# Full two-layer GNN kernel with hand-placed semaphores: pipelined edge message phase in split float32r, packed edge counting, and node phase in reused SBUF

A Trainium2 kernel in raw Bass, reviewed for correctness before it was run.

## The reference

~~~python
import numpy as np
import jax
import jax.numpy as jnp
def _softmax(x, axis=-1):
    return jax.nn.softmax(x, axis=axis)
def _gelu(x):
    return jax.nn.gelu(x, approximate=True)
def _silu(x):
    return jax.nn.silu(x)
def _sigmoid(x):
    return jax.nn.sigmoid(x)
def _layernorm(x, axis=-1, eps=1e-05):
    m = jnp.mean(x, axis=axis, keepdims=True)
    v = jnp.var(x, axis=axis, keepdims=True)
    return (x - m) / jnp.sqrt(v + eps)
def _scatter_add(tgt, idx, src, axis=0):
    return tgt.at[idx].add(src)
def _segment_sum(src, seg, n):
    return jax.ops.segment_sum(src, seg, n)
kernel_name = 'mk_gnn_resnorm_d2_gnn_r32_e8f6f0'
def setup_inputs(seed: int=0):
    np.random.seed(seed)
    _w = jnp.asarray
    def _rec_inputs():
        import jax
        import jax.numpy as jnp
        _gk = jax.random.key(seed)
        x = -0.0002928 + 1 * jax.random.normal(jax.random.fold_in(_gk, 1), (512, 256), jnp.float32)
        src = jax.random.randint(jax.random.fold_in(_gk, 2), (16384,), 0, 512, jnp.int32)
        dst = jnp.minimum((512 * jax.random.uniform(jax.random.fold_in(_gk, 3), (16384,)) ** 2.0).astype(jnp.int32), 16383)
        _o = jnp.argsort(dst, stable=True)
        src = src[_o]
        dst = dst[_o]
        edge_attr_512 = -9.86303e-05 + 0.999976 * jax.random.normal(jax.random.fold_in(_gk, 11), (16384, 512), jnp.float32)
        return (x, src, dst, edge_attr_512)
    x, src, dst, edge_attr_512 = _rec_inputs()
    def _L0_gnn_setup():
        import jax, jax.numpy as jnp
        import numpy as np
        N_NODES = 512
        LN_EPS = 1e-05
        SCALE = 30.0
        def _layer_norm(x, g, b):
            mu = jnp.mean(x, axis=-1, keepdims=True)
            var = jnp.mean(jnp.square(x - mu), axis=-1, keepdims=True)
            return (x - mu) * jax.lax.rsqrt(var + LN_EPS) * g + b
        key = jax.random.key(seed)
        ks = jax.random.split(key, 20)
        N, E, H, EIN, D = (512, 16384, 256, 512, 1024)
        def lin(k, fan_in, fan_out):
            k1, k2 = jax.random.split(k)
            lim = 1.0 / np.sqrt(fan_in)
            w = jax.random.uniform(k1, (fan_in, fan_out), jnp.float32, -lim, lim)
            b = jax.random.uniform(k2, (fan_out,), jnp.float32, -lim, lim)
            return (w, b)
        h_V = jax.random.normal(ks[0], (N, H), jnp.float32)
        h_E = jax.random.normal(ks[1], (E, EIN), jnp.float32)
        edge_idx = jax.random.randint(ks[2], (2, E), 0, N, jnp.int64)
        m0_w, m0_b = lin(ks[3], EIN, H)
        m1_w, m1_b = lin(ks[4], H, H)
        m2_w, m2_b = lin(ks[5], H, H)
        d0_w, d0_b = lin(ks[6], H, D)
        d1_w, d1_b = lin(ks[7], D, D)
        d2_w, d2_b = lin(ks[8], D, H)
        ln1_g = jnp.ones((H,), jnp.float32)
        ln1_b = jnp.zeros((H,), jnp.float32)
        ln2_g = jnp.ones((H,), jnp.float32)
        ln2_b = jnp.zeros((H,), jnp.float32)
        return dict(h_V=h_V, h_E=h_E, edge_idx=edge_idx, m0_w=m0_w, m0_b=m0_b, m1_w=m1_w, m1_b=m1_b, m2_w=m2_w, m2_b=m2_b, d0_w=d0_w, d0_b=d0_b, d1_w=d1_w, d1_b=d1_b, d2_w=d2_w, d2_b=d2_b, ln1_g=ln1_g, ln1_b=ln1_b, ln2_g=ln2_g, ln2_b=ln2_b)
    _L0_gnn_all = _L0_gnn_setup()
    _L0_gnn_in = {k: v for k, v in _L0_gnn_all.items() if k in ('m0_w', 'm0_b', 'm1_w', 'm1_b', 'm2_w', 'm2_b', 'd0_w', 'd0_b', 'd1_w', 'd1_b', 'd2_w', 'd2_b', 'ln1_g', 'ln1_b', 'ln2_g', 'ln2_b')}
    del _L0_gnn_all
    def _L1_gnn_setup():
        import jax, jax.numpy as jnp
        import numpy as np
        N_NODES = 3125
        N_EDGES = 9375
        D_MODEL = 256
        N_HEADS = 8
        D_HEAD = D_MODEL // N_HEADS
        def _layernorm(x, w, b, eps=1e-05):
            mu = jnp.mean(x, axis=-1, keepdims=True)
            var = jnp.var(x, axis=-1, keepdims=True)
            return (x - mu) * jax.lax.rsqrt(var + eps) * w + b
        key = jax.random.key(seed)
        ks = jax.random.split(key, 16)
        d, h = (D_MODEL, D_MODEL)
        s = 1.0 / np.sqrt(d)
        inp = {'x': jax.random.normal(ks[0], (N_NODES, d), dtype=jnp.float32), 'edge_index': jax.random.randint(ks[1], (2, N_EDGES), 0, N_NODES, dtype=jnp.int64), 'Wq': jax.random.normal(ks[2], (d, d), dtype=jnp.float32) * s, 'Wk': jax.random.normal(ks[3], (d, d), dtype=jnp.float32) * s, 'Wv': jax.random.normal(ks[4], (d, d), dtype=jnp.float32) * s, 'O_w': jax.random.normal(ks[5], (d, d), dtype=jnp.float32) * s, 'O_b': jnp.zeros((d,), dtype=jnp.float32), 'ln1_w': jnp.ones((d,), dtype=jnp.float32), 'ln1_b': jnp.zeros((d,), dtype=jnp.float32), 'f1_w': jax.random.normal(ks[6], (d, 2 * d), dtype=jnp.float32) * s, 'f1_b': jnp.zeros((2 * d,), dtype=jnp.float32), 'f2_w': jax.random.normal(ks[7], (2 * d, d), dtype=jnp.float32) / np.sqrt(2 * d), 'f2_b': jnp.zeros((d,), dtype=jnp.float32), 'ln2_w': jnp.ones((d,), dtype=jnp.float32), 'ln2_b': jnp.zeros((d,), dtype=jnp.float32), 'gru_w_ih': jax.random.normal(ks[8], (d, 3 * h), dtype=jnp.float32) * s, 'gru_w_hh': jax.random.normal(ks[9], (h, 3 * h), dtype=jnp.float32) * s, 'gru_b_ih': jnp.zeros((3 * h,), dtype=jnp.float32), 'gru_b_hh': jnp.zeros((3 * h,), dtype=jnp.float32)}
        return inp
    _L1_gnn_all = _L1_gnn_setup()
    _L1_gnn_in = {k: v for k, v in _L1_gnn_all.items() if k in ('Wq', 'Wk', 'Wv', 'O_w', 'O_b', 'ln1_w', 'ln1_b', 'f1_w', 'f1_b', 'f2_w', 'f2_b', 'ln2_w', 'ln2_b', 'gru_w_ih', 'gru_w_hh', 'gru_b_ih', 'gru_b_hh')}
    del _L1_gnn_all
    return {'x': x, 'src': src, 'dst': dst, 'edge_attr_512': edge_attr_512, 'L0_gnn_m0_w': _L0_gnn_in['m0_w'], 'L0_gnn_m0_b': _L0_gnn_in['m0_b'], 'L0_gnn_m1_w': _L0_gnn_in['m1_w'], 'L0_gnn_m1_b': _L0_gnn_in['m1_b'], 'L0_gnn_m2_w': _L0_gnn_in['m2_w'], 'L0_gnn_m2_b': _L0_gnn_in['m2_b'], 'L0_gnn_d0_w': _L0_gnn_in['d0_w'], 'L0_gnn_d0_b': _L0_gnn_in['d0_b'], 'L0_gnn_d1_w': _L0_gnn_in['d1_w'], 'L0_gnn_d1_b': _L0_gnn_in['d1_b'], 'L0_gnn_d2_w': _L0_gnn_in['d2_w'], 'L0_gnn_d2_b': _L0_gnn_in['d2_b'], 'L0_gnn_ln1_g': _L0_gnn_in['ln1_g'], 'L0_gnn_ln1_b': _L0_gnn_in['ln1_b'], 'L0_gnn_ln2_g': _L0_gnn_in['ln2_g'], 'L0_gnn_ln2_b': _L0_gnn_in['ln2_b'], 'L1_gnn_Wq': _L1_gnn_in['Wq'], 'L1_gnn_Wk': _L1_gnn_in['Wk'], 'L1_gnn_Wv': _L1_gnn_in['Wv'], 'L1_gnn_O_w': _L1_gnn_in['O_w'], 'L1_gnn_O_b': _L1_gnn_in['O_b'], 'L1_gnn_ln1_w': _L1_gnn_in['ln1_w'], 'L1_gnn_ln1_b': _L1_gnn_in['ln1_b'], 'L1_gnn_f1_w': _L1_gnn_in['f1_w'], 'L1_gnn_f1_b': _L1_gnn_in['f1_b'], 'L1_gnn_f2_w': _L1_gnn_in['f2_w'], 'L1_gnn_f2_b': _L1_gnn_in['f2_b'], 'L1_gnn_ln2_w': _L1_gnn_in['ln2_w'], 'L1_gnn_ln2_b': _L1_gnn_in['ln2_b'], 'L1_gnn_gru_w_ih': _L1_gnn_in['gru_w_ih'], 'L1_gnn_gru_w_hh': _L1_gnn_in['gru_w_hh'], 'L1_gnn_gru_b_ih': _L1_gnn_in['gru_b_ih'], 'L1_gnn_gru_b_hh': _L1_gnn_in['gru_b_hh']}
def reference(x, src, dst, edge_attr_512, L0_gnn_m0_w, L0_gnn_m0_b, L0_gnn_m1_w, L0_gnn_m1_b, L0_gnn_m2_w, L0_gnn_m2_b, L0_gnn_d0_w, L0_gnn_d0_b, L0_gnn_d1_w, L0_gnn_d1_b, L0_gnn_d2_w, L0_gnn_d2_b, L0_gnn_ln1_g, L0_gnn_ln1_b, L0_gnn_ln2_g, L0_gnn_ln2_b, L1_gnn_Wq, L1_gnn_Wk, L1_gnn_Wv, L1_gnn_O_w, L1_gnn_O_b, L1_gnn_ln1_w, L1_gnn_ln1_b, L1_gnn_f1_w, L1_gnn_f1_b, L1_gnn_f2_w, L1_gnn_f2_b, L1_gnn_ln2_w, L1_gnn_ln2_b, L1_gnn_gru_w_ih, L1_gnn_gru_w_hh, L1_gnn_gru_b_ih, L1_gnn_gru_b_hh):
    import jax
    import jax.numpy as jnp
    def _L0_gnn_ref(h_V, h_E, edge_idx, m0_w, m0_b, m1_w, m1_b, m2_w, m2_b, d0_w, d0_b, d1_w, d1_b, d2_w, d2_b, ln1_g, ln1_b, ln2_g, ln2_b):
        import jax, jax.numpy as jnp
        import numpy as np
        N_NODES = 512
        LN_EPS = 1e-05
        SCALE = 30.0
        def _layer_norm(x, g, b):
            mu = jnp.mean(x, axis=-1, keepdims=True)
            var = jnp.mean(jnp.square(x - mu), axis=-1, keepdims=True)
            return (x - mu) * jax.lax.rsqrt(var + LN_EPS) * g + b
        gelu = lambda x: jax.nn.gelu(x, approximate=False)
        src_idx = edge_idx[0]
        m = gelu(h_E @ m0_w + m0_b)
        m = gelu(m @ m1_w + m1_b)
        m = gelu(m @ m2_w + m2_b)
        dh = jax.ops.segment_sum(m, src_idx, num_segments=N_NODES) / SCALE
        h = _layer_norm(h_V + dh, ln1_g, ln1_b)
        d = gelu(h @ d0_w + d0_b)
        d = gelu(d @ d1_w + d1_b)
        d = d @ d2_w + d2_b
        return _layer_norm(h + d, ln2_g, ln2_b)
    def _L1_gnn_ref(x, edge_index, Wq, Wk, Wv, O_w, O_b, ln1_w, ln1_b, f1_w, f1_b, f2_w, f2_b, ln2_w, ln2_b, gru_w_ih, gru_w_hh, gru_b_ih, gru_b_hh):
        import jax, jax.numpy as jnp
        import numpy as np
        N_NODES = 3125
        N_EDGES = 9375
        D_MODEL = 256
        N_HEADS = 8
        D_HEAD = D_MODEL // N_HEADS
        def _layernorm(x, w, b, eps=1e-05):
            mu = jnp.mean(x, axis=-1, keepdims=True)
            var = jnp.var(x, axis=-1, keepdims=True)
            return (x - mu) * jax.lax.rsqrt(var + eps) * w + b
        N = x.shape[0]
        H, D = (N_HEADS, D_HEAD)
        Q = (x @ Wq).reshape(N, H, D)
        K = (x @ Wk).reshape(N, H, D)
        V = (x @ Wv).reshape(N, H, D)
        score = jnp.einsum('nhd,ngd->nhg', Q, K) / np.sqrt(D)
        score = jax.nn.softmax(score, axis=-1)
        x1 = jnp.einsum('nhg,ngd->nhd', score, V).reshape(N, H * D)
        src, dst = (edge_index[0], edge_index[1])
        msg = x1[dst] * x1[src]
        attn_out = jax.ops.segment_sum(msg, dst, num_segments=N)
        h = attn_out @ O_w + O_b
        h = x + h
        h = _layernorm(h, ln1_w, ln1_b)
        ffn = jax.nn.relu(h @ f1_w + f1_b) @ f2_w + f2_b
        h = _layernorm(h + ffn, ln2_w, ln2_b)
        gi = h @ gru_w_ih + gru_b_ih
        gh = h @ gru_w_hh + gru_b_hh
        gi_r, gi_z, gi_n = jnp.split(gi, 3, axis=-1)
        gh_r, gh_z, gh_n = jnp.split(gh, 3, axis=-1)
        r = jax.nn.sigmoid(gi_r + gh_r)
        z = jax.nn.sigmoid(gi_z + gh_z)
        n = jnp.tanh(gi_n + r * gh_n)
        return (1.0 - z) * n + z * h
    edge_index = jnp.stack([src, dst])
    x = _layernorm(x + _L0_gnn_ref(x, edge_attr_512, edge_index, L0_gnn_m0_w, L0_gnn_m0_b, L0_gnn_m1_w, L0_gnn_m1_b, L0_gnn_m2_w, L0_gnn_m2_b, L0_gnn_d0_w, L0_gnn_d0_b, L0_gnn_d1_w, L0_gnn_d1_b, L0_gnn_d2_w, L0_gnn_d2_b, L0_gnn_ln1_g, L0_gnn_ln1_b, L0_gnn_ln2_g, L0_gnn_ln2_b), axis=-1)
    x = _layernorm(x + _L1_gnn_ref(x, edge_index, L1_gnn_Wq, L1_gnn_Wk, L1_gnn_Wv, L1_gnn_O_w, L1_gnn_O_b, L1_gnn_ln1_w, L1_gnn_ln1_b, L1_gnn_f1_w, L1_gnn_f1_b, L1_gnn_f2_w, L1_gnn_f2_b, L1_gnn_ln2_w, L1_gnn_ln2_b, L1_gnn_gru_w_ih, L1_gnn_gru_w_hh, L1_gnn_gru_b_ih, L1_gnn_gru_b_hh), axis=-1)
    return x
_drawn_inputs = setup_inputs
def setup_inputs(seed=0):
    import zlib
    import numpy as np
    out = dict(_drawn_inputs(seed))
    spreads = {'L0_gnn_ln1_g': (1.0, 0.2),
     'L0_gnn_ln1_b': (0.0, 0.1),
     'L0_gnn_ln2_g': (1.0, 0.2),
     'L0_gnn_ln2_b': (0.0, 0.1),
     'L1_gnn_O_b': (0.0, 0.456),
     'L1_gnn_ln1_w': (1.0, 0.2),
     'L1_gnn_ln1_b': (0.0, 0.1),
     'L1_gnn_f1_b': (0.0, 0.1),
     'L1_gnn_f2_b': (0.0, 0.1),
     'L1_gnn_ln2_w': (1.0, 0.2),
     'L1_gnn_ln2_b': (0.0, 0.1),
     'L1_gnn_gru_b_ih': (0.0, 0.1),
     'L1_gnn_gru_b_hh': (0.0, 0.35)}
    factors = {'edge_attr_512': 8.0,
     'L0_gnn_m0_w': 8.0,
     'L0_gnn_m0_b': 64.0,
     'L0_gnn_m1_w': 5.062,
     'L0_gnn_m1_b': 64.0,
     'L0_gnn_m2_w': 4.636,
     'L0_gnn_m2_b': 123.085,
     'L0_gnn_d0_b': 8.0,
     'L0_gnn_d1_b': 8.0,
     'L0_gnn_d2_b': 3.146}
    for name, (base, spread) in spreads.items():
        noise = np.random.default_rng([zlib.crc32(name.encode()), seed]).standard_normal(out[name].shape)
        drawn = base * np.exp(spread * noise) if base else spread * noise
        out[name] = jnp.asarray(drawn.astype(out[name].dtype))
    for name, factor in factors.items():
        out[name] = (out[name] * factor).astype(out[name].dtype)
    return out
~~~

## The kernel

A first version; none has passed the check yet.

The kernel computes both graph layers in one launch. The edge phase pipelines 32 blocks of 512 edges through three GELU layers. Each float32r operand except the one-hot `src_hot` is split into a high and a low part to keep near-fp32 accuracy, and messages are summed per source node with one-hot matmuls. The same pass counts (source, destination) pairs, packing two source halves into one PSUM number and unpacking every four blocks, so the second layer's gather becomes a matmul with the count matrix. The node phase then reuses the edge buffers' SBUF for the dense layers, head attention, feed-forward and GRU.

~~~python
from contextlib import ExitStack
import concourse.bass as bass
from concourse import mybir
F32 = mybir.dt.float32
F32R = mybir.dt.float32r
BF16 = mybir.dt.bfloat16
FP16 = mybir.dt.float16
I32 = mybir.dt.int32
ALU = mybir.AluOpType
ACT = mybir.ActivationFunctionType
AX_X = mybir.AxisListType.X
P = 128
N = 512
H = 256
E = 16384
EIN = 512
D = 1024
HEADS = 8
DH = H // HEADS
BLK = 512
TB = BLK // P
NBLK = E // BLK
KE = EIN // P
KH = H // P
KD = D // P
NC = N // P
LN_EPS = 1e-5
WINDOW = 4
PACK_BITS = 12
RSQRT_SEED = 0x5F3759DF
COLS = {}
_at = 0
for _name, _n in (("m0_b", KH), ("m1_b", KH), ("ln1_g", KH), ("ln1_b", KH), ("d0_b", KD), ("d1_b", KD),
                  ("t_ln1_w", KH), ("t_ln1_b", KH), ("f1_b", 4), ("t_ln2_w", KH), ("t_ln2_b", KH)):
    COLS[_name] = (_at, _n)
    _at += _n
NCOLS = _at
ROWS = {}
_at = 0
for _name, _n in (("ln1_g", H), ("ln1_b", H), ("d2_b", H), ("ln2_g", H), ("ln2_b", H), ("O_b", H),
                  ("t_ln1_w", H), ("t_ln1_b", H), ("f2_b", H), ("t_ln2_w", H), ("t_ln2_b", H),
                  ("b_ih", 3 * H), ("b_hh", 3 * H)):
    ROWS[_name] = (_at, _n)
    _at += _n
NROWS = _at
def gnn_kernel(nc, x_rows_d, edges_d, src_d, dst_d, w0_d, w1_d, w2_d, m2b_d, cols_d, rows_d, d0_d, d1_d, d2_d,
               wqk_d, wv_d, wo_d, f1_d, f2_d, wih_d, whh_d, out_d):
    ctx = ExitStack()
    with ctx:
        mem = [ctx]
        def sb(name, shape, dt=F32):
            return mem[0].enter_context(nc.sbuf_tensor(name, shape, dt))
        def sem(name):
            return ctx.enter_context(nc.semaphore(name))
        x_rows = sb("x_rows", [P, NC, H])
        cols = sb("cols", [P, NCOLS])
        d0_w = sb("d0_w", [P, KH, D])
        d1_w = sb("d1_w", [P, KD, D])
        count = sb("count", [P, NC, N])
        ident = sb("ident", [P, P])
        edge_mem = ExitStack()
        mem[0] = edge_mem
        w_raw = sb("w_raw", [P, (KE + 2 * KH) * H])
        w_hi = sb("w_hi", [P, (KE + 2 * KH) * H], F32R)
        w_lo = sb("w_lo", [P, (KE + 2 * KH) * H], F32R)
        m2b = sb("m2b", [P, 2, H])
        x_raw = sb("x_raw", [P, 2, KE, BLK])
        x_hi = sb("x_hi", [P, 2, KE, BLK], F32R)
        x_lo = sb("x_lo", [P, 2, KE, BLK], F32R)
        m0 = sb("m0", [P, KH, BLK])
        m0_hi = sb("m0_hi", [P, KH, BLK], F32R)
        m0_lo = sb("m0_lo", [P, KH, BLK], F32R)
        m1 = sb("m1", [P, KH, BLK])
        m1_hi = sb("m1_hi", [P, KH, BLK], F32R)
        m1_lo = sb("m1_lo", [P, KH, BLK], F32R)
        m2_in = sb("m2_in", [P, 2, 2 * H])
        m2 = sb("m2", [P, 2, 2 * H])
        m2_hi = sb("m2_hi", [P, 2, 2 * H], F32R)
        m2_lo = sb("m2_lo", [P, 2, 2 * H], F32R)
        src_hot = sb("src_hot", [P, 2, TB, N], F32R)
        dst_hot = sb("dst_hot", [P, 2, TB, N], BF16)
        pack_hot = sb("pack_hot", [P, 2, TB, 2 * P], BF16)
        iota_i = sb("iota_i", [P, N], I32)
        iota = sb("iota", [P, N], FP16)
        src_i = sb("src_i", [P, E // P], I32)
        dst_i = sb("dst_i", [P, E // P], I32)
        src_f = sb("src_f", [P, E // P])
        dst_f = sb("dst_f", [P, E // P])
        src_far = sb("src_far", [P, E // P])
        src_in = sb("src_in", [P, E // P])
        src_unit = sb("src_unit", [P, E // P])
        packed = w_raw[:, 0:2 * N].bitcast(I32).rearrange("p (r n) -> p r n", r=2)
        part = w_raw[:, 2 * N:4 * N].bitcast(I32).rearrange("p (r n) -> p r n", r=2)
        edge_mem.close()
        node_mem = ExitStack()
        mem[0] = node_mem
        d2_w = sb("d2_w", [P, KD, H])
        wqk = sb("wqk", [P, KH, 2 * H])
        wv = sb("wv", [P, KH, H])
        wo = sb("wo", [P, KH, H])
        f1_w = sb("f1_w", [P, KH, 2 * H])
        f2_w = sb("f2_w", [P, 4, H])
        w_ih = sb("w_ih", [P, KH, 3 * H])
        w_hh = sb("w_hh", [P, KH, 3 * H])
        rows = sb("rows", [P, NROWS])
        sum_T = sb("sum_T", [P, KH, N])
        res = sb("res", [P, NC, H])
        hat = sb("hat", [P, NC, H])
        stats = sb("stats", [P, NC, 6])
        mean_var = sb("mean_var", [P, NC, 2])
        var = sb("var", [P, NC])
        half_var = sb("half_var", [P, NC])
        rstd = sb("rstd", [P, NC])
        sq = sb("sq", [P, NC])
        h_rows = sb("h_rows", [P, NC, H])
        skip = sb("skip", [P, NC, H])
        skip2 = sb("skip2", [P, NC, H])
        xp = sb("xp", [P, NC, H])
        act_T = sb("act_T", [P, KH, N])
        d0_T = sb("d0_T", [P, KD, N])
        d1_T = sb("d1_T", [P, KD, N])
        qk_rows = sb("qk_rows", [P, NC, 2 * H])
        v_rows = sb("v_rows", [P, NC, H])
        probs = sb("probs", [P, NC, HEADS, HEADS])
        top = sb("top", [P, NC * HEADS])
        total = sb("total", [P, NC * HEADS])
        x1 = sb("x1", [P, NC, H])
        w_rz = sb("w_rz", [P, KH, 2 * H])
        b_rz = sb("b_rz", [P, 2 * H])
        b_n = sb("b_n", [P, 2 * H])
        rz = d0_T[:, 0:4]
        gn = d0_T[:, 4:8]
        cand = d1_T[:, 0:2].rearrange("p a (b f) -> p (a b) f", b=2)
        f1_T = d1_T[:, 4:8]
        prod = d0_T[:].rearrange("p (b k) n -> p b (k n)", b=2)
        node_mem.close()
        mem[0] = ctx
        ps = ctx.enter_context(nc.psum_tensor("ps", [P, 8, 512], F32))
        SUM, CNT = 4, 6
        def rows2(bank):
            return ps[:, bank:bank + 2, :].rearrange("p b (c f) -> p (b c) f", c=2)
        def col(name, i):
            at, _ = COLS[name]
            return cols[:, at + i:at + i + 1]
        def row(name, lo=0, n=None):
            at, size = ROWS[name]
            return rows[:, at + lo:at + lo + (n or size)]
        def row_all(name):
            return row(name).rearrange("p (a f) -> p a f", a=1).to_broadcast([P, NC, H])
        x_loaded = [sem("x_loaded0"), sem("x_loaded1")]
        w_loaded, m2b_loaded, idx_loaded = sem("w_loaded"), sem("m2b_loaded"), sem("idx_loaded")
        cols_loaded, early_loaded, late_loaded = sem("cols_loaded"), sem("early_loaded"), sem("late_loaded")
        iota_ready, iota_cast = sem("iota_ready"), sem("iota_cast")
        ident_zero, ident_ready = sem("ident_zero"), sem("ident_ready")
        w_hi_done, w_split = sem("w_hi_done"), sem("w_split")
        idx_step = sem("idx_step")
        x_hi_done, x_lo_done = sem("x_hi_done"), sem("x_lo_done")
        l0_done, l1_done, l2_done = sem("l0_done"), sem("l1_done"), sem("l2_done")
        gelu0, gelu1, gelu2 = sem("gelu0"), sem("gelu1"), sem("gelu2")
        lo0_done, lo1_done, lo2_done = sem("lo0_done"), sem("lo1_done"), sem("lo2_done")
        m2_biased = sem("m2_biased")
        hot_ready, tile_summed = sem("hot_ready"), sem("tile_summed")
        count_out, count_step = sem("count_out"), sem("count_step")
        sum_scaled, sum_turned = sem("sum_scaled"), sem("sum_turned")
        hat_ready, hat_turned, act_ready = sem("hat_ready"), sem("hat_turned"), sem("act_ready")
        skip_ready = sem("skip_ready")
        d0_done, d0_gelu, d1_done, d1_gelu, d2_done = (sem(n) for n in ("d0_done", "d0_gelu", "d1_done", "d1_gelu", "d2_done"))
        qkv_done, qkv_out = sem("qkv_done"), sem("qkv_out")
        scores_ready, exp_done = sem("scores_ready"), sem("exp_done")
        x1_ready, gathered = sem("x1_ready"), sem("gathered")
        o_done, f1_done, f1_relu, f2_done = sem("o_done"), sem("f1_done"), sem("f1_relu"), sem("f2_done")
        gru_done, rz_ready, rz_sig = sem("gru_done"), sem("rz_ready"), sem("rz_sig")
        cand_ready, cand_tanh = sem("cand_ready"), sem("cand_tanh")
        out_ready, out_stored = sem("out_ready"), sem("out_stored")
        dve_step = sem("dve_step")
        block = ctx.enter_context(nc.Block())
        def wait(eng, s, value):
            if not isinstance(value, int) or value > 0:
                eng.wait_ge(s, value)
        LEAD = 2
        ROUNDS = (NBLK - LEAD - 2) // WINDOW
        class Iteration:
            def __init__(self, b, rnd=None):
                self.b, self.rnd = b, rnd
                self.phase, self.par = b % WINDOW, b % 2
            def count(self, per_block, more=0):
                fixed = per_block * self.b + more
                return fixed if self.rnd is None else self.rnd * (WINDOW * per_block) + fixed
            def windows(self, per_window, more=0):
                fixed = per_window * (self.b // WINDOW) + more
                return fixed if self.rnd is None else self.rnd * per_window + fixed
            def first(self):
                return self.rnd is None and self.b == 0
            def has(self, back=0):
                return self.rnd is not None or 0 <= self.b - back < NBLK
        def iterations(eng, one):
            for b in range(LEAD):
                one(Iteration(b))
            with eng.Fori(0, ROUNDS) as rnd:
                for j in range(WINDOW):
                    one(Iteration(LEAD + j, rnd))
            for b in range(LEAD + ROUNDS * WINDOW, NBLK + 1):
                one(Iteration(b))
        def bank0(it):
            return 2 * it.par
        def bank1(it):
            return 2 - 2 * it.par
        @block.sync
        def _(sp):
            def load_x(b, par, split):
                wait(sp, x_lo_done, split)
                src = edges_d[b] if isinstance(b, int) else edges_d[bass.ds(b, 1)].rearrange("a p n -> p (a n)")
                sp.dma_start(x_raw[:, par].rearrange("p k e -> p (k e)"), src).then_inc(x_loaded[par], 16)
            sp.dma_start(w_raw[:, 0:KE * H], w0_d).then_inc(w_loaded, 16)
            load_x(0, 0, 0)
            sp.dma_start(w_raw[:, KE * H:(KE + KH) * H], w1_d).then_inc(w_loaded, 16)
            sp.dma_start(w_raw[:, (KE + KH) * H:], w2_d).then_inc(w_loaded, 16)
            load_x(1, 1, 0)
            with sp.Fori(0, (NBLK - 2) // 2) as g:
                for par in range(2):
                    load_x(g * 2 + (2 + par), par, g * 4 + (2 + 2 * par))
            sp.wait_ge(tile_summed, E // P)
            sp.wait_ge(count_step, 1 + 8 * (NBLK // WINDOW))
            sp.dma_start(rows[:], rows_d.to_broadcast([P, NROWS])).then_inc(late_loaded, 16)
            for dst, src in ((d2_w, d2_d), (wqk, wqk_d), (wv, wv_d), (wo, wo_d), (f1_w, f1_d), (f2_w, f2_d),
                             (w_ih, wih_d), (w_hh, whh_d)):
                sp.dma_start(dst[:].rearrange("p a b -> p (a b)"), src).then_inc(late_loaded, 16)
            for c in range(NC):
                sp.wait_ge(out_ready, c + 1)
                sp.dma_start(out_d[c], hat[:, c]).then_inc(out_stored, 16)
            sp.wait_ge(out_stored, 16 * NC)
        LATE = 16 * 9
        @block.gpsimd
        def _(pool):
            pool.iota(iota_i[:], [[1, N]], base=0, channel_multiplier=0).then_inc(iota_ready, 1)
            pool.memset(ident[:], 0.0).then_inc(ident_zero, 1)
            pool.wait_ge(ident_zero, 1)
            pool.affine_select(out=ident[:], in_=ident[:], compare_op=ALU.not_equal, fill=1.0, base=0,
                               pattern=[[-1, P]], channel_multiplier=1).then_inc(ident_ready, 1)
        @block.scalar
        def _(act):
            act.dma_start(src_i[:], src_d).then_inc(idx_loaded, 16)
            act.dma_start(dst_i[:], dst_d).then_inc(idx_loaded, 16)
            act.dma_start(cols[:], cols_d).then_inc(cols_loaded, 16)
            act.dma_start(m2b[:].rearrange("p a f -> p (a f)"), m2b_d.to_broadcast([P, 2 * H])).then_inc(m2b_loaded, 16)
            act.dma_start(x_rows[:].rearrange("p c f -> p (c f)"), x_rows_d).then_inc(early_loaded, 16)
            act.dma_start(d0_w[:].rearrange("p a b -> p (a b)"), d0_d).then_inc(early_loaded, 16)
            act.dma_start(d1_w[:].rearrange("p a b -> p (a b)"), d1_d).then_inc(early_loaded, 16)
            act.wait_ge(cols_loaded, 16)
            def edge(it):
                if it.has(1):
                    for h in range(2):
                        act.wait_ge(m2_biased, it.count(2, h - 1))
                        wait(act, lo2_done, it.count(2, h - 3))
                        nc.scalar.activation(m2[:, h], m2_in[:, h], ACT.Gelu)
                        wait(act, tile_summed, it.count(4, 2 * h - 6))
                        nc.scalar.activation(m2_hi[:, h], m2_in[:, h], ACT.Gelu).then_inc(gelu2, 1)
                if it.has():
                    for done, lo_done, read, out, out_hi, bank, bias, signal in (
                            (l0_done, lo0_done, l1_done, m0, m0_hi, bank0(it), "m0_b", gelu0),
                            (l1_done, lo1_done, l2_done, m1, m1_hi, bank1(it), "m1_b", gelu1)):
                        for m in range(KH):
                            act.wait_ge(done, it.count(2, m + 1))
                            wait(act, lo_done, it.count(2, m - 1))
                            nc.scalar.activation(out[:, m], ps[:, bank + m], ACT.Gelu, bias=col(bias, m))
                            wait(act, read, it.count(2, 0))
                            nc.scalar.activation(out_hi[:, m], ps[:, bank + m], ACT.Gelu,
                                                 bias=col(bias, m)).then_inc(signal, 1)
                if it.phase == 0 and it.has(1):
                    act.wait_ge(tile_summed, it.count(4, 0))
                    act.wait_ge(count_step, it.windows(8, -7))
                    for r in range(2):
                        nc.scalar.activation(packed[:, r], ps[:, CNT + r], ACT.Copy).then_inc(count_out, 1)
            iterations(act, edge)
            for m in range(KH):
                nc.scalar.activation(sum_T[:, m], ps[:, SUM + m], ACT.Copy, scale=1.0 / 30.0).then_inc(sum_scaled, 1)
            turned = [0]
            def affine(scale=None, bias=None):
                turned[0] += 1
                act.wait_ge(hat_turned, turned[0])
                for k in range(KH):
                    if scale:
                        nc.scalar.activation(act_T[:, k], ps[:, 2 + k], ACT.Identity, bias=col(bias, k),
                                             scale=col(scale, k)).then_inc(act_ready, 1)
                    else:
                        nc.scalar.activation(act_T[:, k], ps[:, 2 + k], ACT.Copy).then_inc(act_ready, 1)
            affine("ln1_g", "ln1_b")
            for m in range(KD):
                act.wait_ge(d0_done, m + 1)
                nc.scalar.activation(d0_T[:, m], ps[:, 4 + m % 4], ACT.Gelu, bias=col("d0_b", m)).then_inc(d0_gelu, 1)
            for m in range(KD):
                act.wait_ge(d1_done, m + 1)
                nc.scalar.activation(d1_T[:, m], ps[:, m % 4], ACT.Gelu, bias=col("d1_b", m)).then_inc(d1_gelu, 1)
            affine()
            for c in range(NC):
                act.wait_ge(qkv_done, c + 1)
                nc.scalar.activation(qk_rows[:, c], ps[:, c % 2], ACT.Copy).then_inc(qkv_out, 1)
                nc.scalar.activation(v_rows[:, c], ps[:, 4 + c % 2, 0:H], ACT.Copy).then_inc(qkv_out, 1)
            act.wait_ge(scores_ready, 1)
            nc.scalar.activation(probs[:], probs[:], ACT.Exp, scale=float(DH) ** -0.5).then_inc(exp_done, 1)
            affine()
            affine("t_ln1_w", "t_ln1_b")
            for m in range(4):
                act.wait_ge(f1_done, m + 1)
                nc.scalar.activation(f1_T[:, m], ps[:, 4 + m], ACT.Relu, bias=col("f1_b", m)).then_inc(f1_relu, 1)
            affine("t_ln2_w", "t_ln2_b")
            for c in range(NC):
                act.wait_ge(rz_ready, c + 1)
                nc.scalar.activation(rz[:, c], rz[:, c], ACT.Sigmoid).then_inc(rz_sig, 1)
                if c:
                    act.wait_ge(cand_ready, c)
                    nc.scalar.activation(cand[:, c - 1], cand[:, c - 1], ACT.Tanh).then_inc(cand_tanh, 1)
            act.wait_ge(cand_ready, NC)
            nc.scalar.activation(cand[:, NC - 1], cand[:, NC - 1], ACT.Tanh).then_inc(cand_tanh, 1)
        @block.vector
        def _(dve):
            W0, W1, W2 = (0, KE * H), (KE * H, (KE + KH) * H), ((KE + KH) * H, (KE + 2 * KH) * H)
            def split_x(par, count_hi, landed, freed):
                dve.wait_ge(x_loaded[par], landed)
                wait(dve, l0_done, freed)
                nc.vector.tensor_copy(x_hi[:, par], x_raw[:, par]).then_inc(x_hi_done, 1)
            def rest_x(par, half, hi):
                dve.wait_ge(x_hi_done, hi)
                ks = slice(2 * half, 2 * half + 2)
                nc.vector.tensor_tensor(x_lo[:, par, ks], x_raw[:, par, ks], x_hi[:, par, ks].bitcast(F32),
                                        ALU.subtract).then_inc(x_lo_done, 1)
            nc.vector.memset(count[:], 0.0).then_inc(count_step, 1)
            for n, (lo, hi) in enumerate((W0, W1, W2)):
                dve.wait_ge(w_loaded, 48)
                nc.vector.tensor_copy(w_hi[:, lo:hi], w_raw[:, lo:hi]).then_inc(w_hi_done, 1)
                if n == 0:
                    split_x(0, 1, 16, 0)
                dve.wait_ge(w_hi_done, n + 1)
                nc.vector.tensor_tensor(w_lo[:, lo:hi], w_raw[:, lo:hi], w_hi[:, lo:hi].bitcast(F32),
                                        ALU.subtract).then_inc(w_split, 1)
                if n == 0:
                    rest_x(0, 0, 1)
                    rest_x(0, 1, 1)
            dve.wait_ge(idx_loaded, 32)
            dve.wait_ge(iota_ready, 1)
            nc.vector.tensor_copy(iota[:], iota_i[:]).then_inc(idx_step, 1)
            nc.vector.tensor_copy(dst_f[:], dst_i[:]).then_inc(idx_step, 1)
            nc.vector.tensor_copy(src_f[:], src_i[:]).then_inc(idx_step, 1)
            dve.wait_ge(idx_step, 3)
            nc.vector.tensor_scalar(src_far[:], src_f[:], float(N // 2), None, ALU.is_ge).then_inc(idx_step, 1)
            dve.wait_ge(idx_step, 4)
            nc.vector.scalar_tensor_tensor(src_in[:], src_far[:], -float(N // 2), src_f[:], ALU.mult,
                                           ALU.add).then_inc(idx_step, 1)
            nc.vector.tensor_scalar(src_unit[:], src_far[:], float((1 << PACK_BITS) - 1), 1.0, ALU.mult,
                                    ALU.add).then_inc(idx_step, 1)
            dve.wait_ge(idx_step, 6)
            dve.wait_ge(m2b_loaded, 16)
            def hot(it, t):
                wait(dve, tile_summed, it.count(4, t - 7))
                at = bass.ds(it.count(4, t), 1)
                nc.vector.tensor_scalar(dst_hot[:, it.par, t], iota[:], dst_f[:, at], None, ALU.is_equal)
                nc.vector.tensor_scalar(pack_hot[:, it.par, t], iota[:, 0:2 * P], src_in[:, at], src_unit[:, at],
                                        ALU.is_equal, ALU.mult)
                nc.vector.tensor_scalar(src_hot[:, it.par, t], iota[:], src_f[:, at], None,
                                        ALU.is_equal).then_inc(hot_ready, 1)
            def rest(it, m, gelu, x, hi, lo, signal, back=0):
                dve.wait_ge(gelu, it.count(2, m + 1 - 2 * back))
                nc.vector.tensor_tensor(lo[:, m], x[:, m], hi[:, m].bitcast(F32), ALU.subtract).then_inc(signal, 1)
            def unpack(it, r):
                dve.wait_ge(count_out, it.windows(2, r - 1))
                dve.wait_ge(count_step, it.windows(8, 4 * r - 7))
                nc.vector.tensor_scalar(part[:, 0], packed[:, r], (1 << PACK_BITS) - 1, None,
                                        ALU.bitwise_and).then_inc(count_step, 1)
                nc.vector.tensor_scalar(part[:, 1], packed[:, r], PACK_BITS, None,
                                        ALU.logical_shift_right).then_inc(count_step, 1)
                for q in range(2):
                    dve.wait_ge(count_step, it.windows(8, 4 * r + q - 6))
                    s = 2 * q + r
                    nc.vector.tensor_tensor(count[:, s], count[:, s], part[:, q], ALU.add).then_inc(count_step, 1)
            def edge(it):
                nxt = 1 - it.par
                more = it.rnd is not None or it.b + 1 < NBLK
                counted = it.phase == 1 and (it.rnd is not None or it.b >= WINDOW)
                if it.has(1):
                    for h in range(2):
                        dve.wait_ge(l2_done, it.count(2, h - 1))
                        wait(dve, gelu2, it.count(2, h - 3))
                        nc.vector.tensor_tensor(m2_in[:, h], ps[:, (2 - bank0(it)) + h], m2b[:].rearrange("p a f -> p (a f)"),
                                                ALU.add).then_inc(m2_biased, 1)
                if more:
                    landed = 16 * ((it.b + 1) // 2 + 1)
                    if it.rnd is not None:
                        landed = it.rnd * (16 * WINDOW // 2) + landed
                    split_x(nxt, None, landed, it.count(2, 0))
                if it.has(1):
                    rest(it, 0, gelu2, m2, m2_hi, m2_lo, lo2_done, 1)
                if more:
                    rest_x(nxt, 0, it.count(1, 2))
                if it.has(1):
                    rest(it, 1, gelu2, m2, m2_hi, m2_lo, lo2_done, 1)
                if counted:
                    unpack(it, 0)
                if it.has():
                    rest(it, 0, gelu0, m0, m0_hi, m0_lo, lo0_done)
                    if more:
                        rest_x(nxt, 1, it.count(1, 2))
                    hot(it, 0)
                    rest(it, 1, gelu0, m0, m0_hi, m0_lo, lo0_done)
                    hot(it, 1)
                    hot(it, 2)
                    rest(it, 0, gelu1, m1, m1_hi, m1_lo, lo1_done)
                    hot(it, 3)
                    rest(it, 1, gelu1, m1, m1_hi, m1_lo, lo1_done)
                if counted:
                    unpack(it, 1)
            iterations(dve, edge)
            for r in range(2):
                unpack(Iteration(NBLK), r)
            steps = [0]
            def link(ins):
                steps[0] += 1
                ins.then_inc(dve_step, 1)
                dve.wait_ge(dve_step, steps[0])
            def norm_stats(src, chunks=range(NC)):
                cs = slice(chunks[0], chunks[-1] + 1)
                for c in chunks:
                    ins = nc.vector.bn_stats(stats[:, c], src[:, c])
                link(ins)
                for c in chunks:
                    ins = nc.vector.bn_aggr(mean_var[:, c], stats[:, c])
                link(ins)
                link(nc.vector.tensor_scalar(var[:, cs], mean_var[:, cs, 1], LN_EPS, None, ALU.add))
                nc.vector.tensor_scalar(half_var[:, cs], var[:, cs], 0.5, None, ALU.mult)
                link(nc.vector.tensor_scalar(sq[:, cs].bitcast(I32), var[:, cs].bitcast(I32), 1, None,
                                             ALU.logical_shift_right))
                link(nc.vector.tensor_scalar(rstd[:, cs].bitcast(I32), sq[:, cs].bitcast(I32), -1.0, float(RSQRT_SEED),
                                             ALU.mult, ALU.add))
                for _ in range(3):
                    link(nc.vector.tensor_tensor(sq[:, cs], rstd[:, cs], rstd[:, cs], ALU.mult))
                    link(nc.vector.tensor_tensor(sq[:, cs], sq[:, cs], half_var[:, cs], ALU.mult))
                    link(nc.vector.scalar_tensor_tensor(rstd[:, cs], sq[:, cs], 1.5, rstd[:, cs], ALU.subtract, ALU.mult,
                                                        reverse0=True))
            def normed(src, out, c):
                return nc.vector.tensor_scalar(out[:, c], src[:, c], mean_var[:, c, 0:1], rstd[:, c:c + 1],
                                               ALU.subtract, ALU.mult)
            def norm(src):
                norm_stats(src)
                for c in range(NC):
                    normed(src, hat, c).then_inc(hat_ready, 1)
            def rows_after(weight, bias, add):
                dve.wait_ge(hat_ready, hats[0])
                link(nc.vector.tensor_tensor(h_rows[:], hat[:], row_all(weight), ALU.mult))
                link(nc.vector.tensor_tensor(h_rows[:], h_rows[:], row_all(bias), ALU.add))
                if add:
                    link(nc.vector.tensor_tensor(skip[:], h_rows[:], row_all(add), ALU.add))
            hats = [0]
            dve.wait_ge(early_loaded, 48)
            dve.wait_ge(sum_turned, 1)
            link(nc.vector.tensor_tensor(res[:], x_rows[:], rows2(0), ALU.add))
            norm(res)
            hats[0] += NC
            dve.wait_ge(late_loaded, LATE)
            rows_after("ln1_g", "ln1_b", "d2_b")
            link(nc.vector.tensor_tensor(skip2[:], x_rows[:], row_all("ln2_b"), ALU.add))
            nc.vector.tensor_tensor(w_rz[:], w_ih[:, :, 0:2 * H], w_hh[:, :, 0:2 * H], ALU.add)
            link(nc.vector.tensor_tensor(b_rz[:], row("b_ih", 0, 2 * H), row("b_hh", 0, 2 * H), ALU.add))
            dve.wait_ge(d2_done, 1)
            link(nc.vector.tensor_tensor(res[:], rows2(4), skip[:], ALU.add))
            norm_stats(res)
            for c in range(NC):
                ins = normed(res, hat, c)
            link(ins)
            link(nc.vector.tensor_tensor(hat[:], hat[:], row_all("ln2_g"), ALU.mult))
            link(nc.vector.tensor_tensor(res[:], hat[:], skip2[:], ALU.add))
            norm_stats(res)
            for c in range(NC):
                normed(res, xp, c).then_inc(hat_ready, 1)
            hats[0] += NC
            dve.wait_ge(hat_ready, hats[0])
            link(nc.vector.tensor_tensor(skip[:], xp[:], row_all("O_b"), ALU.add))
            pairs = [P, HEADS, HEADS, DH]
            for c in range(NC):
                dve.wait_ge(qkv_out, 2 * c + 2)
                q = qk_rows[:, c, 0:H].rearrange("p (h a d) -> p h a d", h=HEADS, a=1).to_broadcast(pairs)
                k = qk_rows[:, c, H:2 * H].rearrange("p (a g d) -> p a g d", a=1, g=HEADS).to_broadcast(pairs)
                view = prod[:, c % 2].rearrange("p (h g d) -> p h g d", h=HEADS, g=HEADS)
                link(nc.vector.tensor_tensor(view, q, k, ALU.mult))
                nc.vector.tensor_reduce(probs[:, c], view, AX_X, ALU.add).then_inc(dve_step, 1)
                steps[0] += 1
            dve.wait_ge(dve_step, steps[0])
            flat = probs[:].rearrange("p c h g -> p (c h) g")
            def each_g(t):
                return t[:].rearrange("p (r a) -> p r a", a=1).to_broadcast([P, NC * HEADS, HEADS])
            link(nc.vector.tensor_reduce(top[:], flat, AX_X, ALU.max))
            nc.vector.tensor_tensor(flat, flat, each_g(top), ALU.subtract).then_inc(scores_ready, 1)
            dve.wait_ge(exp_done, 1)
            link(nc.vector.tensor_reduce(total[:], flat, AX_X, ALU.add))
            link(nc.vector.reciprocal(total[:], total[:]))
            link(nc.vector.tensor_tensor(flat, flat, each_g(total), ALU.mult))
            for c in range(NC):
                sm = probs[:, c].rearrange("p h (a g) -> p h a g", a=1).to_broadcast([P, HEADS, DH, HEADS])
                v = v_rows[:, c].rearrange("p (a g d) -> p a d g", a=1, g=HEADS).to_broadcast([P, HEADS, DH, HEADS])
                view = prod[:, c % 2].rearrange("p (h d g) -> p h d g", h=HEADS, d=DH)
                link(nc.vector.tensor_tensor(view, sm, v, ALU.mult))
                nc.vector.tensor_reduce(x1[:, c].rearrange("p (h d) -> p h d", h=HEADS), view, AX_X,
                                        ALU.add).then_inc(x1_ready, 1)
            dve.wait_ge(gathered, 1)
            dve.wait_ge(x1_ready, NC)
            for c in range(NC):
                nc.vector.tensor_tensor(hat[:, c], x1[:, c], rows2(0)[:, c], ALU.mult).then_inc(hat_ready, 1)
            hats[0] += NC
            dve.wait_ge(o_done, 1)
            link(nc.vector.tensor_tensor(res[:], rows2(4), skip[:], ALU.add))
            norm(res)
            hats[0] += NC
            rows_after("t_ln1_w", "t_ln1_b", "f2_b")
            dve.wait_ge(f2_done, 1)
            link(nc.vector.tensor_tensor(res[:], rows2(0), skip[:], ALU.add))
            norm(res)
            hats[0] += NC
            rows_after("t_ln2_w", "t_ln2_b", None)
            for c in range(NC):
                dve.wait_ge(gru_done, c + 1)
                nc.vector.tensor_tensor(rz[:, c], ps[:, 2 * (c % 2)], b_rz[:], ALU.add).then_inc(rz_ready, 1)
                nc.vector.tensor_tensor(gn[:, c, 0:H], ps[:, 2 * (c % 2) + 1, 0:H], row("b_ih", 2 * H, H), ALU.add)
                link(nc.vector.tensor_tensor(gn[:, c, H:2 * H], ps[:, 2 * (c % 2) + 1, H:2 * H], row("b_hh", 2 * H, H),
                                             ALU.add))
                dve.wait_ge(rz_sig, c + 1)
                link(nc.vector.tensor_tensor(gn[:, c, H:2 * H], gn[:, c, H:2 * H], rz[:, c, 0:H], ALU.mult))
                nc.vector.tensor_tensor(cand[:, c], gn[:, c, 0:H], gn[:, c, H:2 * H], ALU.add).then_inc(cand_ready, 1)
            for c in range(NC):
                dve.wait_ge(cand_tanh, c + 1)
                link(nc.vector.tensor_tensor(res[:, c], h_rows[:, c], cand[:, c], ALU.subtract))
                link(nc.vector.tensor_tensor(res[:, c], res[:, c], rz[:, c, H:2 * H], ALU.mult))
                link(nc.vector.tensor_tensor(res[:, c], res[:, c], cand[:, c], ALU.add))
                link(nc.vector.tensor_tensor(res[:, c], res[:, c], xp[:, c], ALU.add))
            norm_stats(res)
            for c in range(NC):
                normed(res, hat, c).then_inc(out_ready, 1)
        @block.tensor
        def _(pe):
            def w(n, k, m, part):
                at = ((0, KE, KE + KH)[n] + k) * H
                return part[:, at + m * P:at + (m + 1) * P]
            def passes(a_hi, a_lo, b_hi, b_lo):
                return (a_hi, b_hi), (a_hi, b_lo), (a_lo, b_hi)
            def layer(it, n, bank, hi, lo, chunks, free, free_count, in_ready, in_count, done):
                for m in range(KH):
                    wait(pe, free, it.count(*free_count(m)))
                    for k in range(chunks):
                        if m == 0:
                            for s, value in in_ready(k):
                                pe.wait_ge(s, value)
                        ops = passes(w(n, k, m, w_hi), w(n, k, m, w_lo), hi[:, k], lo[:, k])
                        for i, (a, b) in enumerate(ops):
                            last = nc.tensor.matmul(ps[:, bank + m], a, b, start=(k == 0 and i == 0),
                                                    stop=(k == chunks - 1 and i == 2))
                    last.then_inc(done, 1)
            def sum_tile(it, t):
                par = 1 - it.par
                pe.wait_ge(hot_ready, it.count(4, t - 3))
                pe.wait_ge(lo2_done, it.count(2, t // 2 - 1))
                lone = it.rnd is None
                first, final = lone and it.b == 1 and t == 0, lone and it.b == NBLK and t == TB - 1
                phase = (it.phase - 1) % WINDOW
                if phase == 0 and t == 0 and not first:
                    pe.wait_ge(count_out, it.windows(2, 0))
                half, at = t // 2, (t % 2) * H
                for m in range(KH):
                    for i, part in enumerate((m2_hi, m2_lo)):
                        nc.tensor.matmul(ps[:, SUM + m], part[:, half, at + m * P:at + (m + 1) * P], src_hot[:, par, t],
                                         start=(first and i == 0), stop=(final and i == 1), skip_group_check=True)
                for r in range(2):
                    last = nc.tensor.matmul(ps[:, CNT + r], pack_hot[:, par, t, r * P:(r + 1) * P], dst_hot[:, par, t],
                                            start=(phase == 0 and t == 0), stop=(phase == WINDOW - 1 and t == TB - 1),
                                            skip_group_check=True)
                last.then_inc(tile_summed, 1)
            def messages(it):
                for t in range(TB):
                    h = t // 2
                    if t % 2 == 0:
                        pe.wait_ge(gelu0, it.count(2, h + 1))
                    if t == 0:
                        pe.wait_ge(lo1_done, it.count(2, 2))
                    out = ps[:, bank0(it) + h, (t % 2) * H:(t % 2 + 1) * H]
                    for k in range(KH):
                        e = slice(t * P, (t + 1) * P)
                        at = (KE + KH + k) * H
                        ops = passes(m1_hi[:, k, e], m1_lo[:, k, e], w_hi[:, at:at + H], w_lo[:, at:at + H])
                        for i, (a, b) in enumerate(ops):
                            last = nc.tensor.matmul(out, a, b, start=(k == 0 and i == 0), stop=(k == KH - 1 and i == 2))
                    if t % 2:
                        last.then_inc(l2_done, 1)
            def edge(it):
                if it.has():
                    if it.first():
                        pe.wait_ge(w_split, 1)
                    layer(it, 0, bank0(it), x_hi[:, it.par], x_lo[:, it.par], KE, gelu1, lambda m: (2, m - 1),
                          lambda k: [(x_lo_done, it.count(2, k // 2 + 1))] if k % 2 == 0 else [], None, l0_done)
                if it.has(1):
                    sum_tile(it, 0)
                    sum_tile(it, 1)
                if it.has():
                    if it.first():
                        pe.wait_ge(w_split, 3)
                    layer(it, 1, bank1(it), m0_hi, m0_lo, KH, m2_biased, lambda m: (2, m - 1),
                          lambda k: [(lo0_done, it.count(2, k + 1))], None, l1_done)
                if it.has(1):
                    sum_tile(it, 2)
                    sum_tile(it, 3)
                if it.has():
                    messages(it)
            iterations(pe, edge)
            def turn(src, k, c, out):
                return nc.tensor.transpose(out, src, ident[:])
            pe.wait_ge(sum_scaled, 2)
            pe.wait_ge(ident_ready, 1)
            for c in range(NC):
                for m in range(KH):
                    last = nc.tensor.transpose(rows2(0)[:, c, m * P:(m + 1) * P], sum_T[:, m, c * P:(c + 1) * P], ident[:])
            last.then_inc(sum_turned, 1)
            hats = [0]
            acts = [0]
            def turn_rows(src):
                for c in range(NC):
                    hats[0] += 1
                    pe.wait_ge(hat_ready, hats[0])
                    for k in range(KH):
                        last = nc.tensor.transpose(ps[:, 2 + k, c * P:(c + 1) * P], src[:, c, k * P:(k + 1) * P], ident[:])
                last.then_inc(hat_turned, 1)
                acts[0] += KH
                pe.wait_ge(act_ready, acts[0])
            def to_columns(weights, chunks, m, rhs, bank):
                for k in range(chunks):
                    last = nc.tensor.matmul(ps[:, bank], weights[:, k, m * P:(m + 1) * P], rhs[:, k], start=(k == 0),
                                            stop=(k == chunks - 1))
                return last
            def to_rows(lhs, chunks, weights, bank):
                for c in range(NC):
                    for k in range(chunks):
                        last = nc.tensor.matmul(rows2(bank)[:, c], lhs[:, k, c * P:(c + 1) * P], weights[:, k],
                                                start=(k == 0), stop=(k == chunks - 1))
                return last
            turn_rows(hat)
            pe.wait_ge(early_loaded, 48)
            for m in range(KD):
                if m >= 4:
                    pe.wait_ge(d0_gelu, m - 3)
                to_columns(d0_w, KH, m, act_T, 4 + m % 4).then_inc(d0_done, 1)
            pe.wait_ge(d0_gelu, KD)
            for m in range(KD):
                if m >= 4:
                    pe.wait_ge(d1_gelu, m - 3)
                to_columns(d1_w, KD, m, d0_T, m % 4).then_inc(d1_done, 1)
            pe.wait_ge(d1_gelu, KD)
            pe.wait_ge(late_loaded, LATE)
            to_rows(d1_T, KD, d2_w, 4).then_inc(d2_done, 1)
            turn_rows(xp)
            for c in range(NC):
                if c >= 2:
                    pe.wait_ge(qkv_out, 2 * c - 2)
                for bank, weights, width in ((c % 2, wqk, 2 * H), (4 + c % 2, wv, H)):
                    for k in range(KH):
                        last = nc.tensor.matmul(ps[:, bank, 0:width], act_T[:, k, c * P:(c + 1) * P], weights[:, k],
                                                start=(k == 0), stop=(k == KH - 1))
                last.then_inc(qkv_done, 1)
            pe.wait_ge(count_step, 1 + 8 * (NBLK // WINDOW))
            pe.wait_ge(x1_ready, NC)
            to_rows(count, NC, x1, 0).then_inc(gathered, 1)
            turn_rows(hat)
            to_rows(act_T, KH, wo, 4).then_inc(o_done, 1)
            turn_rows(hat)
            for m in range(4):
                to_columns(f1_w, KH, m, act_T, 4 + m).then_inc(f1_done, 1)
            pe.wait_ge(f1_relu, 4)
            to_rows(f1_T, 4, f2_w, 0).then_inc(f2_done, 1)
            turn_rows(hat)
            for c in range(NC):
                if c >= 2:
                    pe.wait_ge(cand_ready, c - 1)
                bank = 2 * (c % 2)
                for k in range(KH):
                    nc.tensor.matmul(ps[:, bank], act_T[:, k, c * P:(c + 1) * P], w_rz[:, k], start=(k == 0),
                                     stop=(k == KH - 1))
                for at, wn in ((0, w_ih), (H, w_hh)):
                    for k in range(KH):
                        last = nc.tensor.matmul(ps[:, bank + 1, at:at + H], act_T[:, k, c * P:(c + 1) * P],
                                                wn[:, k, 2 * H:3 * H], start=(k == 0), stop=(k == KH - 1))
                last.then_inc(gru_done, 1)
def kernel(**inputs):
    import numpy as np
    import concourse.bacc as bacc
    from concourse.bass_utils import run_bass_kernel_spmd
    a = {k: np.asarray(v) for k, v in inputs.items()}
    def chunked(w):
        return np.ascontiguousarray(w.reshape(-1, P, w.shape[1]).transpose(1, 0, 2).reshape(P, -1))
    L0, L1 = "L0_gnn_", "L1_gnn_"
    col_src = {"m0_b": L0 + "m0_b", "m1_b": L0 + "m1_b", "ln1_g": L0 + "ln1_g", "ln1_b": L0 + "ln1_b",
               "d0_b": L0 + "d0_b", "d1_b": L0 + "d1_b", "t_ln1_w": L1 + "ln1_w", "t_ln1_b": L1 + "ln1_b",
               "f1_b": L1 + "f1_b", "t_ln2_w": L1 + "ln2_w", "t_ln2_b": L1 + "ln2_b"}
    row_src = {"ln1_g": L0 + "ln1_g", "ln1_b": L0 + "ln1_b", "d2_b": L0 + "d2_b", "ln2_g": L0 + "ln2_g",
               "ln2_b": L0 + "ln2_b", "O_b": L1 + "O_b", "t_ln1_w": L1 + "ln1_w", "t_ln1_b": L1 + "ln1_b",
               "f2_b": L1 + "f2_b", "t_ln2_w": L1 + "ln2_w", "t_ln2_b": L1 + "ln2_b", "b_ih": L1 + "gru_b_ih",
               "b_hh": L1 + "gru_b_hh"}
    data = [
        ("x_rows", chunked(a["x"])),
        ("edges", np.ascontiguousarray(a["edge_attr_512"].reshape(NBLK, BLK, KE, P).transpose(0, 3, 2, 1)
                                       .reshape(NBLK, P, KE * BLK))),
        ("src", np.ascontiguousarray(a["src"].reshape(E // P, P).T)),
        ("dst", np.ascontiguousarray(a["dst"].reshape(E // P, P).T)),
        ("w0", chunked(a[L0 + "m0_w"])), ("w1", chunked(a[L0 + "m1_w"])), ("w2", chunked(a[L0 + "m2_w"])),
        ("m2b", np.concatenate([a[L0 + "m2_b"]] * 2).reshape(1, 2 * H)),
        ("cols", np.ascontiguousarray(np.concatenate([a[col_src[n]].reshape(-1, P) for n in COLS]).T)),
        ("rows", np.concatenate([a[row_src[n]] for n in ROWS]).reshape(1, NROWS)),
        ("d0", chunked(a[L0 + "d0_w"])), ("d1", chunked(a[L0 + "d1_w"])), ("d2", chunked(a[L0 + "d2_w"])),
        ("wqk", chunked(np.concatenate([a[L1 + "Wq"], a[L1 + "Wk"]], axis=1))), ("wv", chunked(a[L1 + "Wv"])),
        ("wo", chunked(a[L1 + "O_w"])), ("f1", chunked(a[L1 + "f1_w"])), ("f2", chunked(a[L1 + "f2_w"])),
        ("wih", chunked(a[L1 + "gru_w_ih"])), ("whh", chunked(a[L1 + "gru_w_hh"])),
    ]
    nc = bacc.Bacc("TRN2", target_bir_lowering=False, num_devices=1)
    aps = [nc.dram_tensor(f"in_{n}_dram", v.shape, mybir.dt.from_np(v.dtype), kind="ExternalInput").ap() for n, v in data]
    out = nc.dram_tensor("out_dram", (NC, P, H), F32, kind="ExternalOutput").ap()
    gnn_kernel(nc, *aps, out)
    result = run_bass_kernel_spmd(nc, [{f"in_{n}_dram": v for n, v in data}], core_ids=[0])
    return result.results[0]["out_dram"].reshape(N, H)
~~~

## The check

The check is the build for the chip, then a run in the instruction-level simulator with its race detector on. The run must end, and the outputs must be finite and agree with the reference within bounds. The ways it can end:

A. it passes
B. a data race: two accesses to the same memory (SBUF, PSUM or DRAM) that nothing orders, a PSUM bank conflict among them
C. a semaphore race: a wait that different increments can meet, or an increment or clear that is not ordered with a wait and can change what the wait sees
D. deadlock or hang: instructions wait on each other for ever, whether the build finds the cycle, the simulator stops, or the run times out
E. NaN or inf turns up in an output or on the way
F. wrong values: finite, but they differ from the reference by more than the check allows
G. a read of memory that was never written or still holds another tile's data, or an access out of bounds
H. the build refuses the kernel: no space, an operand or instruction that the hardware rules do not allow, or a check of the builder such as low-precision accumulation
I. the chip stops the program with an error

## The review, before the run

**Trips.** `iterations` runs b = 0 and 1, then 7 rounds of four (2..29), then 30, 31 and 32. `count` adds `rnd * 4 * per_block`, and parity and phase stay fixed across rounds. SP loads blocks 0 and 1, then 15 pairs, up to block 31.

**x buffers.** Loading block b waits `x_lo_done` ≥ 2(b-1), the last read of block b-2. DVE waits `landed` = 16·((b+1)//2+1); block 30, prepared at b=29, gives 64+192 = 256, its 16th load. Only one load per parity semaphore is in flight. `split_x` also waits `l0_done` ≥ 2b, so PE has left that `x_hi`/`x_lo` slot.

**PSUM banks 0-3.**
- `bank0(b)` equals `bank1(b-1)`. Layer 0 waits `gelu1` ≥ 2(b-1)+m+1.
- Layer 1 reuses the previous message banks after `m2_biased` ≥ 2(b-1)+m+1.
- `messages` overwrites layer 0's bank after `gelu0` ≥ 2b+h+1.
- Two start groups share a message bank, but the first has finished. By the Trainium skill's "PSUM — Partial Sum Buffer", a start clears bits and not data, so this is safe.

**Activations.** `m0`/`m1` wait for DVE's low-part read two steps back. `m0_hi`/`m1_hi` wait for the previous block's consumer. `m2_hi` waits `tile_summed` ≥ 4(b-2)+2h+2. The low parts inherit that order through the gelu semaphores. `hot` waits 4(b-2)+t+1.

**Counts.** ACT copies banks 6 and 7 after `tile_summed` ≥ 4b and `count_step` ≥ 8W-7. PE restarts them after `count_out` ≥ 2W. `unpack` takes eight steps per window with a wait before each dependent step. Seven windows unpack in the loop and one after it, so 1+64 = 65, exactly what SP and PE wait for. A window holds 2048 edges, so each field is below 4096 and the packed sum is at most 2^23, exact in fp32.

**Deadlock.** At each b, PE runs L0(b), S01(b-1), L1(b), S23(b-1), M(b). Every needed DVE or ACT result comes from an earlier step of the same or previous iteration. ACT's phase-0 copy needs S23(b-1), which does not depend on that copy. No cycle was found.

**Reused SBUF.** The edge total is about 205,968 bytes per partition and the node total is smaller. Both are below the roughly 208 KiB that "SBUF — State Buffer" gives. Late loads wait `tile_summed` = 128 and `count_step` = 65. These cover `packed`/`part` in `w_raw`, the weights, `m2b` and `x_raw`. Node writes by ACT and DVE follow `tile_summed`, `sum_turned` or `hat_turned`.

**Node phase.** `hat_ready` runs 4, 8, 12, 16, 20 on both sides; `act_ready` runs 2 to 10. `late_loaded` is nine DMAs, 144. PE's reads of `hat` finish before `d2_done`, `o_done`, `f2_done` and `gru_done`, which precede its rewrites. GRU bank pairs are reused after `cand_ready` ≥ c-1. Dependent DVE steps use `link` or a named wait; `half_var` is covered by the following linked step.

**Layouts and numerics.** `count[:, s]` with s = 2q+r matches the source chunk, and its transpose product gives rows by destination. Softmax subtracts the maximum before a positive scale. The bit-seeded reciprocal root with three Newton steps reaches fp32 level. The omitted low·low term is negligible. `n + z(h-n)` matches the reference. All buffers read are fully written, including `count` by memset and `ident`.

**Least trust.** The `hot` operands are the weakest place: `dst_f[:, at]`, `src_in[:, at]` and `src_unit[:, at]` are per-partition scalars at register-held offsets, two in one instruction. If the builder refuses that form, or the mixed fp32/int32 add in `unpack`, the build fails. Next comes the detector's view of aliased buffers, where many orders are only transitive.

A 0.58, B 0.10, C 0.03, D 0.04, E 0.02, F 0.07, G 0.03, H 0.12, I 0.01

Forecast: A

## The result

The version passed the check.

## Why

One run is shown and it passed, so the build accepted the kernel, the detector reported nothing and the values agreed. No earlier try and no run with a part left out is shown. The slips below are reasoned from the code and not run.

**PSUM banks 0-3.** Layer 0 of block b writes `bank0(b)`, which is `bank1(b-1)`. Its wait `gelu1, lambda m: (2, m - 1)` gives 2(b-1)+m+1, so ACT has finished both GELU reads of that bank. Layer 1 reuses the banks of the previous messages under `m2_biased` with the same count. `messages` waits `pe.wait_ge(gelu0, it.count(2, h + 1))` before overwriting layer 0's bank. `gelu0` is raised only by the second of the two activations that read the bank; raised by the first, it would let DVE's `rest` read `m0_hi` before ACT has written it. PE's write would still be held back, since `messages` also waits `lo1_done` ≥ 2b+2 at t = 0, and that follows both reads of the bank.

**One-hot slots.** `wait(dve, tile_summed, it.count(4, t - 7))` is 4(b-2)+t+1, exactly tile t of the block that last used the slot. With `t - 8` this wait alone would end one tile early. The overwrite would still be ordered: DVE has by then waited `gelu2` ≥ 2(b-1)+2, which ACT raises after `tile_summed` ≥ 4(b-2)+4.

**Packed counts.** A window is 4 blocks, 2048 edges. Each field is at most 2048, below 4096, and the packed sum is at most 2048·4096 = 2^23, exact in fp32. The weights 1 and 4096 are exact in bf16. A window of 8 blocks could put 4096 into the low field, which carries into the high one for a pair repeated that often. `iota` in FP16 holds 0 to 511 exactly; bf16 has too few bits above 256.

**Count hand-over.** In window W, PE restarts banks 6 and 7 only after `pe.wait_ge(count_out, it.windows(2, 0))`. ACT rewrites `packed` after `count_step` reaches 8W-7 at block step 4W. Seven unpacks run in the loop and one after it: 1 + 8·8 = 65, the value SP and PE wait for. Without the last unpack, SP would wait at 57 for ever.

**Loads.** `load_x` for block b waits `x_lo_done` ≥ 2(b-1), so block b-2 on the same semaphore has landed and been consumed. The three weight loads share `w_loaded`, and DVE waits for all 48. Waits of 16 and 32 for the first one or two loads would be ambiguous, since parts of different DMAs can make up the same count.

**Reused SBUF.** The edge layout needs 205,968 bytes per partition, the node layout 199,760 (53,904 shared plus 145,856). The late loads stand behind `sp.wait_ge(tile_summed, E // P)` and `count_step` 65. The second matters because `packed` and `part` lie in `w_raw`, under `d2_w`. With only the first wait, the `d2_w` load could land on counts that DVE is still unpacking.

**Unsignalled writes.** `dst_hot`, `pack_hot`, `m0`, `m1` and `m2` carry no increment of their own. A later instruction on the same engine carries it (`hot_ready`, `gelu0`, `gelu1`, `gelu2`). The pass is consistent with the detector crediting in-order completion within an engine.

**Numerics.** Three products of the split operands leave out low·low; the low parts are themselves written as float32r, and nothing shown measures that rounding. The seed `RSQRT_SEED` is computed through fp32 arithmetic and loses low bits, which three Newton steps repair.

**Not settled.** How close the outputs come to the bounds, how much slack any wait has, and whether every split product or Newton step is needed.

## On a chip

By the Trainium skill's "ScalarE activation tables: per-element evaluation and per-set limits", GELU on the chip is a fitted table with a stated error bound. The margin of the outputs there is open, as is float32r rounding, for which nothing is shown. Timing is likewise unmeasured: nothing shown times the kernel.

## The review in hindsight

The forecast was right. The step that decided it was working every guard out as a count for block b-1 or b-2, for example `tile_summed` ≥ 4(b-2)+t+1 and 1+64 = 65 for `count_step`, and then checking that the late loads wait for both ends of the edge phase. The size of the packed fields was also checked with numbers and not taken on trust.

The place it trusted least, per-partition scalars at register-held offsets and the mixed fp32/int32 add in `unpack`, was accepted by the build. That could not be closed by reading, so holding some weight for H was fair.

One gap is real but small. The review did not name the increments that stand for the edge phase's earlier unsignalled writes, such as `hot_ready` on `src_hot` covering `dst_hot` and `pack_hot`. It used that order without saying that the hand-over of `dst_hot` and `pack_hot` rests on it.

## What to carry to other kernels

In a hand-synchronised pipeline, write each wait as "block b minus how many, part m" and compare it with the last reader of the slot, including the prologue, the loop and the tail. When one SBUF region serves two phases, find every late user of the old layout, small views into other buffers included, and check that each new write over those bytes, from whichever engine or DMA, is ordered after it. When several DMAs that can be in flight together share a semaphore, a wait for less than their full total does not say which of them has landed. For packed counters, bound the largest field and the largest sum by the number of items between resets.
